# A change to a kernel

A Trainium2 kernel in raw Bass. Each change is traced through the code before it is run; then its result is given, and at the end why.

## The inputs

From the reference program:

~~~python
kernel_name = 'mk_gnn_resnorm_d2_gnn_r32_3bb84b'
~~~

The reference program's inputs, by name, type and shape:

~~~text
x: float32 [256, 768]
src: int32 [4096]
dst: int32 [4096]
L0_gnn_W1: float32 [768, 6144]
L0_gnn_a_src1: float32 [8, 768]
L0_gnn_a_dst1: float32 [8, 768]
L0_gnn_b1: float32 [6144]
L0_gnn_W2: float32 [6144, 768]
L0_gnn_a_src2: float32 [1, 768]
L0_gnn_a_dst2: float32 [1, 768]
L0_gnn_b2: float32 [768]
L1_gnn_W1: float32 [768, 1024]
L1_gnn_a_src1: float32 [4, 256]
L1_gnn_a_dst1: float32 [4, 256]
L1_gnn_b1: float32 [1024]
L1_gnn_g1: float32 [1024]
L1_gnn_be1: float32 [1024]
L1_gnn_Wr1: float32 [768, 1024]
L1_gnn_br1: float32 [1024]
L1_gnn_W2: float32 [1024, 768]
L1_gnn_a_src2: float32 [1, 768]
L1_gnn_a_dst2: float32 [1, 768]
L1_gnn_b2: float32 [768]
L1_gnn_g2: float32 [768]
L1_gnn_be2: float32 [768]
L1_gnn_Wr2: float32 [1024, 768]
L1_gnn_br2: float32 [768]
~~~

## The kernel

This version passes the check below. Parts that the changes do not touch are left out, as marked.

~~~python
from contextlib import ExitStack
import concourse.bass as bass
from concourse import mybir
ALU = mybir.AluOpType
ACT = mybir.ActivationFunctionType
F32 = mybir.dt.float32
F32R = mybir.dt.float32r
BF16 = mybir.dt.bfloat16
I32 = mybir.dt.int32
P = 128
N = 256
NT = N // P
D = 768
KD = D // P
H0 = 8
H1, C1 = 4, 256
HC = H1 * C1
KH = HC // P
E = 4096
ET = E // P
BANK = 512
SLOPE = 0.2
EPS = 1e-5
FAR = -1.0e30
CH = KD
RG = 3
POOL_CH = CH
DVE_CH = CH - POOL_CH
FIRST = 1
PHASES = 2 * H0
A_CONV2, A_GAT1A, A_GAT1B, A_GAT2 = H0, H0 + 1, H0 + 2, H0 + 3
HH = H1 // 2
HW = HH * C1
def block1_plan():
# ... lines 35 to 38 left out
    used0 = CH * PHASES
    def group(what, part, k, width, who, slots, used):
# ... lines 41 to 45 left out
        for m, (slot, need) in enumerate(zip(slots, used)):
# ... lines 47 to 50 left out
            plan.append(dict(what=what, part=part, k=k + m, width=width, raw_group=g, raw_at=m * width,
                             first=m == 0, chunks=len(slots), free=free, full=16 * loads[g],
# ... lines 53 to 56 left out
    slots_w = CH * D // HW
    wide = 4 * KD
    for i in range(0, wide, 3):
        slots, needs = [], []
        for j in range(i, i + 3):
            slots.append(j % slots_w)
            if j < slots_w:
                needs.append(used0 - CH + (HW * (j + 1) - 1) // D + 1)
            else:
                needs.append(used0 + j - slots_w + 1)
        half, k = divmod(i, KD)
        group("W1" if half < 2 else "Wr1", half % 2, k, HW, "dve" if i in (6, 9) else "pool", slots, needs)
    for i in range(0, 2 * KH, 2):
        slots, needs = [], []
        for j in (i, i + 1):
            slot = (j + 4) % CH
            slots.append(slot)
            if j < CH:
# ... lines 75 to 77 left out
            else:
                needs.append(used0 + wide + j - CH + 1)
        group("W2" if i < KH else "Wr2", 0, i % KH, D, "dve" if i in (6, 12) else "pool", slots, needs)
    return plan
def build_gnn(nc, x, src, dst, b0_W1, b0_as1, b0_ad1, b0_b1, b0_W2, b0_as2, b0_ad2, b0_b2,
# ... lines 83 to 85 left out
    wide_chunks = 2 * KD
    ctx = ExitStack()
    with ctx:
        def sb(name, shape, dt=F32):
            return ctx.enter_context(nc.sbuf_tensor(name, shape, dt))
        def sem(name):
            return ctx.enter_context(nc.semaphore(name))
        x_sb = sb("x_sb", [P, NT, D])
        xT_hi = sb("xT_hi", [P, KD, N], F32R)
        xT_lo = sb("xT_lo", [P, KD, N], F32R)
        counts = sb("counts", [P, NT, N])
        far = sb("far", [P, NT, N])
        ident = sb("ident", [P, P])
        zeros = sb("zeros", [P, BANK], BF16)
# ... lines 100 to 105 stand in the diff
        att = sb("att", [P, 2 * HC])
        hs = sb("hs", [P, NT * HC])
        h_hi = sb("h_hi", [P, NT * HC], F32R)
        h_lo = sb("h_lo", [P, NT * HC], F32R)
        pT_hi = sb("pT_hi", [P, H1, NT, N], F32R)
# ... lines 111 to 116 left out
        e2 = sb("e2", [P, H1, NT, N])
        b1_plus = sb("b1_plus", [P, H0 * KD])
        b1_minus = sb("b1_minus", [P, H0 * KD])
        b1_rows = sb("b1_rows", [H0 * KD, P])
# ... lines 121 to 142 left out
        half = sb("half", [P, 1])
        hot_homes = [t.bitcast(BF16) for t in (am[:].rearrange("p a b c -> p (a b c)"),
                                               z[:], rows_hc[:, 0:2, :].rearrange("p a c -> p (a c)"),
                                               rows_hc[:, 2:4, :].rearrange("p a c -> p (a c)"))]
        per_home = ET // len(hot_homes)
# ... lines 148 to 154 stand in the diff
        NAT_AT = [0, 6 * BANK]
        X1T_AT = [3 * BANK, 5 * BANK]
        X1T_PARTS = [4, KD]
        H1_PART = KH // 2
# ... lines 159 to 164 stand in the diff
        chunk_used = sem("chunk_used")
        first_loaded = sem("first_loaded")
        x_loaded = sem("x_loaded")
        b2_loaded = sem("b2_loaded")
        edges_loaded = sem("edges_loaded")
# ... lines 170 to 173 left out
        zeros_set = sem("zeros_set")
        consts = sem("consts")
        iota_ready = sem("iota_ready")
        xT_ps = sem("xT_ps")
# ... lines 178 to 186 stand in the diff
        b1_ready = sem("b1_ready")
        xb_done = sem("xb_done")
        hs_done = sem("hs_done")
        h_lo0_done = sem("h_lo0_done")
# ... lines 191 to 251 left out
        FIRST_PHASE = 0
# ... lines 253 to 258 left out
        def split_hi(eng, p, c, reused=True):
            if p is FIRST_PHASE and c == 0:
                eng.wait_ge(first_loaded, 16)
            elif c % 2 == 0 or p is FIRST_PHASE and c == 1:
                eng.wait_ge(raw_full[c // 2], 16 * p + 16)
            if reused:
                eng.wait_ge(chunk_used, CH * p + c - CH + 1)
            eng.activation(slot_hi(c), raw_chunk(c), ACT.Copy).then_inc(hi_done, 1)
        def lo_count(p, c):
            if c < POOL_CH and not (p is FIRST_PHASE and c < FIRST):
# ... lines 269 to 272 left out
        def split_lo(eng, p, c):
            eng.wait_ge(hi_done, CH * p + c + 1)
            eng.tensor_tensor(slot_lo(c), raw_chunk(c), slot_hi(c).bitcast(F32), ALU.subtract)\
               .then_inc(lo_count(p, c)[0], 1)
        def split_hi1(eng, q):
            if q["first"]:
# ... lines 279 to 326 left out
        def projected(h):
            return CH if isinstance(h, int) and h == 0 else 2 * CH * h
        def late(a):
            return a - H0
        def before_late(a):
            return before(a) - 2 * H0
# ... lines 333 to 342 left out
        def h1T_at(half_at, i):
            return (4 + 2 * i + half_at) * BANK
# ... lines 345 to 352 left out
        WT_AT = [T_AT, 2 * BANK]
# ... lines 354 to 364 left out
        def _(sp):
            w1 = b0_W1.rearrange("(k p) (h c) -> p k h c", p=P, c=D)
            w2 = b0_W2.rearrange("(h k p) c -> p h k c", p=P, k=KD)
# ... lines 368 to 386 left out
            sp.wait_ge(counted, NT)
# ... lines 388 to 391 left out
            with sp.Fori(2, H0) as h:
                load_phase(2 * h - 1, w1_of(h))
                load_phase(2 * h, w2_of(h - 1))
            load_phase(PHASES - 1, w2_of(H0 - 1))
            views = {"W1": b1_W1, "Wr1": b1_Wr1, "W2": b1_W2, "Wr2": b1_Wr2}
            for q in plan:
                if not q["first"]:
# ... lines 399 to 414 left out
        def _(pool):
            pool.memset(half[:, :], -0.5).then_inc(half_set, 1)
            pool.memset(zeros[:, :], 0.0).then_inc(zeros_set, 1)
            pool.memset(ident[:, :], 0.0).then_inc(consts, 1)
            pool.wait_ge(consts, 1)
# ... lines 420 to 425 stand in the diff
                for i in tiles:
                    pool.wait_ge(h_hi_done, 2 * a + i + 1)
                    pool.tensor_tensor(feat(h_lo, a, i), summed(a, i), feat(h_hi, a, i).bitcast(F32),
                                       ALU.subtract).then_inc(h_lo_done, 1)
# ... lines 430 to 438 left out
            for i in range(NT):
                pool.tensor_tensor(x_sb[:, i, :], x_sb[:, i, :], rows_d[:, 3, :], ALU.add).then_inc(xb_done, 1)
            with pool.Fori(1, H0) as h:
                head(h)
            def inverse_root(n, i):
                pool.wait_ge(ve_done, NT * n + i + 1)
                pool.tensor_tensor(rstd[:, i:i + 1], ve[:, i:i + 1], half[:, :], ALU.pow).then_inc(rstd_done, 1)
                if n == 2:
                    pool.wait_ge(rstd_done, NT * n + i + 1)
                    pool.tensor_tensor(rstd[:, i:i + 1], rstd[:, i:i + 1], rz[:, i:i + 1], ALU.mult)\
                        .then_inc(rstd_scaled, 1)
                    pool.wait_ge(rstd_scaled, i + 1)
                if (n, i) in ON_ACT:
                    pool.wait_ge(rstd_done, NT * n + i + 1)
                    pool.wait_ge(minus_mean_done, ON_ACT.index((n, i)) + 1)
                    pool.tensor_tensor(offset[:, i:i + 1], minus_mean[:, i:i + 1], rstd[:, i:i + 1], ALU.mult)\
# ... lines 455 to 478 left out
            pool.tensor_tensor(rows_d[:, 2, :], rows_d[:, 2, :], rows_d[:, 3, :], ALU.add).then_inc(be_added, 1)
# ... lines 480 to 483 left out
            for i in range(NT):
                pool.tensor_tensor(shift(i), x_sb[:, i, :], rows_d[:, 2, :], ALU.add).then_inc(shifted, 1)
# ... lines 486 to 497 left out
            pool.tensor_tensor(y1, y1, rows_d[:, 1, :], ALU.mult).then_inc(scaled, 1)
# ... lines 499 to 501 left out
        def _(act):
            def load_att(n, a_src, a_dst, width, reused=True):
                if reused:
                    act.wait_ge(a_dst_done, 2 * n)
                for half_at, v in ((0, a_src), (1, a_dst)):
                    act.dma_start(att[:, half_at * width:(half_at + 1) * width], v.partition_broadcast(P))\
                       .then_inc(att_loaded, 16)
            def att_row(t, h):
                return t[bass.ds(h, 1), :]
            act.wait_ge(half_set, 1)
            act.activation(rstd[:, 0:1], half[:, :], ACT.Exp)
# ... lines 513 to 528 stand in the diff
                        act.wait_ge(tile0_done, tile0)
                    elif i == 0 or tile0 is not None:
                        act.wait_ge(chunk_used, chunks)
                    act.activation(feat(hs, a, i), source_at(a, i), ACT.Copy).then_inc(hs_done, 1)
            def projected_hi(h):
                act.wait_ge(a_dst_done, 2 * h + 2)
                for i in range(NT):
                    act.activation(feat(h_hi, h, i), source_at(h, i), ACT.Copy).then_inc(h_hi_done, 1)
            def features_hi(a, tiles=range(NT)):
                for i in tiles:
# ... lines 539 to 542 left out
                    act.activation(feat(h_hi, a, i), summed(a, i), ACT.Copy).then_inc(h_hi_done, 1)
            def layer_norm(n, i, to, t):
                act.wait_ge(offset_done, ON_ACT.index((n, i)) + 1)
                act.activation(to, t, ACT.Identity, bias=offset[:, i:i + 1], scale=rstd[:, i:i + 1])\
                   .then_inc(act_normed, 1)
            y = [z[:, i * D:(i + 1) * D] for i in range(NT)]
            def exps(a):
                act.wait_ge(bias_done, 2 * a + 2)
                for k in range(first_head(a), first_head(a) + heads_of(a)):
                    for i in range(NT):
                        c = 2 * k + i
                        act.activation(e1[:, k, i, :], am[:, k, i, :], ACT.Exp, bias=bias1[:, c:c + 1])\
                           .then_inc(exps_done, 1)
                        act.activation(e2[:, k, i, :], am[:, k, i, :], ACT.Exp, bias=bias2[:, c:c + 1],
                                       scale=SLOPE).then_inc(exps_done, 1)
            def exps0(h):
                act.wait_ge(bias_done, 2 * h + 2)
                for i in (1, 0):
                    act.activation(e1[:, 0, i, :], am_at(i), ACT.Exp, bias=bias1[:, i:i + 1]).then_inc(e_done, 1)
                    act.activation(am_at(i), am_at(i), ACT.Exp, bias=bias2[:, i:i + 1], scale=SLOPE)\
                       .then_inc(e_done, 1)
            def weights_hi(a):
                for k in range(heads_of(a)):
                    act.wait_ge(pT_ps, pT_before(a) + k + 1)
                    at = pT_at(a, k)
                    act.activation(pT_hi[:, first_head(a) + k, :, :].rearrange("p j n -> p (j n)"),
                                   ps[:, at:at + 2 * N], ACT.Copy).then_inc(pT_hi_done, 1)
            def weights_tiles_hi(a):
                for i in range(NT):
                    act.wait_ge(wt_ps, tiles_before(a) + i + 1)
                    act.activation(*weights_tile(pT_hi, i), ACT.Copy).then_inc(wt_hi_done, 1)
            def elu(h):
                for q in range(3):
                    act.wait_ge(agg_done, 3 * h + q + 1)
                    for c in range(2):
                        t = 2 * q + c
                        at = elu_at(h, q) + c * N
                        act.activation(z[:, t * N:(t + 1) * N], ps[:, at:at + N], ACT.Relu,
                                       bias=b1_minus[:, bass.ds(KD * h + t, 1)], scale=-1.0).then_inc(elu_relu, 1)
# ... lines 582 to 587 left out
            def elu_hi(h, q):
                act.wait_ge(z_done, 6 * h + 2 * q + 2)
                at = elu_at(h, q)
                act.activation(zT_hi[:, 2 * q:2 * q + 2, :].rearrange("p k n -> p (k n)"),
                               ps[:, at:at + 2 * N], ACT.Copy, bias=-1.0).then_inc(z_hi_done, 1)
            def att_for(h, last=False):
                if last:
                    load_att(h, b0_as2[0:1, :], b0_ad2[0:1, :], D)
                else:
                    load_att(h, att_row(b0_as1, h), att_row(b0_ad1, h), D)
            def softmax_and_elu(h, last=False):
# ... lines 599 to 601 left out
                for c in range(4):
                    split_hi(act, 2 * h + 1, c)
                weights_hi(h)
                for c in (4, 5):
                    split_hi(act, 2 * h + 1, c)
                elu(h)
            def head(h, last=False):
# ... lines 609 to 618 stand in the diff
            split_hi(act, 2, 3)
            weights_hi(0)
            act.wait_ge(b1_ready, 2)
            elu(0)
            split_hi(act, 2, 4)
            split_hi(act, 2, 5)
            softmax_and_elu(1)
            with act.Fori(2, H0 - 1) as h:
                head(h)
            head(H0 - 1, last=True)
            act.wait_ge(xb_done, NT)
            act.dma_start(rows_d[:, 3, :], b1_br2.partition_broadcast(P)).then_inc(rows_loaded, 16)
            def chunks_hi(first, end):
                for q in plan[first:end]:
                    split_hi1(act, q)
            for i in range(NT):
                features_copy(A_CONV2, CH * PHASES, tile0=1, tiles=(i,))
# ... lines 636 to 638 left out
            load_att(A_GAT1A, b1_as1.rearrange("h c -> (h c)"), b1_ad1.rearrange("h c -> (h c)"), HC)
# ... lines 640 to 643 left out
            for i in range(NT):
                for part in range(2):
                    act.wait_ge(x1T_ps, 2 * i + part + 1)
                    act.activation(*x1T_part(xT_hi, i, part), ACT.Copy).then_inc(x1T_hi_done, 1)
            features_copy(A_GAT1A, None, tile0=2, tiles=(0,))
            chunks_hi(9, 14)
            features_copy(A_GAT1A, plan[KD - 1]["n"] + 1, tile0=2, tiles=(1,))
# ... lines 651 to 654 left out
            features_copy(A_GAT1B, plan[2 * KD - 1]["n"] + 1)
# ... lines 656 to 668 left out
            def h1_hi(half_at, i):
                act.wait_ge(h1T_ps, NT * half_at + i + 1)
                act.activation(*h1T_part(zT_hi, half_at, i), ACT.Copy).then_inc(h1T_hi_done, 1)
# ... lines 672 to 681 left out
            features_copy(A_GAT2, plan[4 * KD + KH - 1]["n"] + 1, tile0=3, tiles=(1,))
# ... lines 683 to 690 left out
        def _(pe):
            def pieces(i):
                return ((0, BANK, 0), (BANK, D, BANK)) if i == 0 else ((0, N, D), (N, D, 2 * BANK))
            def product(at, i, lhs_hi, lhs_lo, w_hi, w_lo, start, stop, bank2_wait=None, piece=None):
                last = None
                for n, (a, b) in enumerate(three(lhs_hi, lhs_lo, w_hi, w_lo)):
                    for lo, hi, to in pieces(i) if piece is None else pieces(i)[piece:piece + 1]:
                        if to == 2 * BANK and n == 0 and bank2_wait is not None:
                            pe.wait_ge(*bank2_wait)
                        last = pe.matmul(ps[:, at + to:at + to + hi - lo], a, b[:, lo:hi],
                                         start=start and n == 0 and to != D,
                                         stop=stop and n == PASSES - 1, skip_group_check=True)
# ... lines 703 to 707 left out
            def keep_warm(times, at):
                for _ in range(times):
                    pe.matmul(ps[:, at:at + BANK], zeros[:, 0:P], zeros[:, :], start=True, stop=True)
            def project_chunk(p, h, c, loop=False, at=PROJ):
                chunk(p, c)
                for i in range(NT):
                    by_piece = c == 0 and i == 1 and loop
                    for piece in (0, 1) if by_piece else (None,):
                        wait = (z_lo_done, 3 * h - 2) if by_piece else None
                        last = product(at, i, node_tile(xT_hi, c, i), node_tile(xT_lo, c, i),
                                       slot_hi(c), slot_lo(c), c == 0, c == CH - 1, wait, piece=piece)
# ... lines 719 to 727 left out
            def scores(a):
                pe.wait_ge(a_src_done, before(a) + 2 * heads_of(a))
                for k in range(heads_of(a)):
                    for j in range(NT):
                        c, at = 2 * (first_head(a) + k) + j, s_at(a, k) + j * P
                        last = pe.transpose(ps[:, at:at + P], a_s[:, c:c + 1].to_broadcast([P, P]), ident[:, :])
                last.then_inc(scores_bc, 1)
            def weights(a):
                for k in range(heads_of(a)):
# ... lines 737 to 740 left out
                    t = e2 if scaled_late(a) else am
                    for j in range(NT):
                        for i in range(NT):
                            at = pT_at(a, k) + j * N + i * P
                            last = pe.transpose(ps[:, at:at + P], t[:, first_head(a) + k, i, j * P:(j + 1) * P],
                                                ident[:, :])
                    last.then_inc(pT_ps, 1)
            def weights_tiles(a):
                for i in range(NT):
                    pe.wait_ge(p_done, before(a) + i + 1)
                    for j in range(NT):
                        last = pe.transpose(ps[:, WT_AT[i] + j * P:WT_AT[i] + (j + 1) * P],
                                            e2[:, 0, i, j * P:(j + 1) * P], ident[:, :])
                    last.then_inc(wt_ps, 1)
            def aggregate_T(h):
                pe.wait_ge(h_lo0_done, 2 * h + 2)
                pe.wait_ge(pT_lo_done, h + 1)
                for q in range(3):
                    for c in range(2):
                        ch = (2 * q + c) * P
                        at = elu_at(h, q) + c * N
                        for j in range(NT):
                            f = [feat(t, 0, j)[:, ch:ch + P] for t in (h_hi, h_lo)]
                            for n, (a, b) in enumerate(three(*f, pT_hi[:, 0, j, :], pT_lo[:, 0, j, :])):
                                last = pe.matmul(ps[:, at:at + N], a, b,
                                                 start=c == 0 and j == 0 and n == 0,
                                                 stop=j == NT - 1 and n == PASSES - 1, skip_group_check=True)
                    last.then_inc(agg_done, 1)
            def aggregate(a):
                pe.wait_ge(h_lo_done, 2 * late(a) + 2)
                for i in range(NT):
                    pe.wait_ge(wt_lo_done, tiles_before(a) + i + 1)
                    for j in range(NT):
                        w = [t[:, 0, j, i * P:(i + 1) * P] for t in (pT_hi, pT_lo)]
                        for n, (l, r) in enumerate(three(*w, feat(h_hi, a, j), feat(h_lo, a, j))):
                            for lo, hi in ((0, BANK), (BANK, D)):
# ... lines 777 to 779 left out
            pe.wait_ge(zeros_set, 1)
            keep_warm(8, PROJ)
            pe.wait_ge(consts, 2)
            pe.wait_ge(x_loaded, 16)
# ... lines 784 to 814 stand in the diff
            def clear_acc(b):
                pe.matmul(ps[:, ACC + b * BANK:ACC + (b + 1) * BANK], zeros[:, 0:P], zeros[:, :],
                          start=True, stop=False, skip_group_check=True)
            pe.wait_ge(h_lo0_done, NT)
# ... lines 819 to 823 left out
            def rest_of_head(h):
                for c in range(CH):
# ... lines 826 to 833 left out
            with pe.Fori(2, H0) as h:
                for c in range(CH):
                    project_chunk(2 * h - 1, h, c, loop=True)
                rest_of_head(h)
            def last_accumulate(c, i, piece=None):
                return product(ACC, i, node_tile(zT_hi, c, i), node_tile(zT_lo, c, i), slot_hi(c), slot_lo(c),
                               False, c == CH - 1, piece=piece)
            for c in range(CH):
                if c % 2 == 0:
                    pe.wait_ge(z_lo_done, 3 * (H0 - 1) + c // 2 + 1)
# ... lines 844 to 846 left out
            for c in range(CH):
                last_accumulate(c, 1, piece=1)
            pe.wait_ge(hs_done, 2 * late(A_CONV2) + 1)
            for c in range(CH):
                last_accumulate(c, 1, piece=0).then_inc(chunk_used, 1)
            pe.wait_ge(z_lo_done, 3 * H0)
# ... lines 853 to 861 left out
            def transpose_x1(i):
# ... lines 863 to 866 left out
                for k in range(KD):
                    at = X1T_AT[i] + k * P
                    last = pe.transpose(ps[:, at:at + P], x_sb[:, i, k * P:(k + 1) * P], ident[:, :])
# ... lines 870 to 873 left out
            def wide_product(q, at, tiles=range(NT)):
                pe.wait_ge(lo_by[q["who"]], q["lo"])
                k, w = q["k"], q["ring_at"]
                for i in tiles:
                    to = at + i * HC + q["part"] * HW
                    for n, (a, b) in enumerate(three(node_tile(xT_hi, k, i), node_tile(xT_lo, k, i),
                                                     ring_hi[:, w:w + HW], ring_lo[:, w:w + HW])):
                        last = pe.matmul(ps[:, to:to + HW], a, b, start=k == 0 and n == 0,
                                         stop=k == KD - 1 and n == PASSES - 1)
                if NT - 1 in tiles:
                    last.then_inc(chunk_used, 1)
                elif k == KD - 1:
# ... lines 886 to 891 left out
            w1a, w1b, wr1a, wr1b = (plan[n * KD:(n + 1) * KD] for n in range(4))
# ... lines 893 to 903 left out
            def aggregate_half(a):
                pe.wait_ge(h_lo_done, 2 * late(a) + 2)
                pe.wait_ge(pT_lo_done, pT_before(a) + HH)
                for i in range(NT):
                    for k in range(HH):
                        for j in range(NT):
                            f = [feat(t, a, j)[:, k * C1:(k + 1) * C1] for t in (h_hi, h_lo)]
                            w = [t[:, first_head(a) + k, j, i * P:(i + 1) * P] for t in (pT_hi, pT_lo)]
                            for n, (l, r) in enumerate(three(*w, *f)):
                                to = i * HC + (a - A_GAT1A) * HW + k * C1
                                last = pe.matmul(ps[:, to:to + C1], l, r, start=k == 0 and j == 0 and n == 0,
                                                 stop=j == NT - 1 and n == PASSES - 1, skip_group_check=True)
                    last.then_inc(nat_done, 1)
            for q in wr1a:
# ... lines 918 to 921 left out
                wide_product(q, 4 * BANK)
            def transpose_h1(half_at, i):
                pe.wait_ge(h1_done, NT * half_at + i + 1)
                for k in range(H1_PART):
                    at = h1T_at(half_at, i) + k * P
                    ch = i * HC + (half_at * H1_PART + k) * P
                    last = pe.transpose(ps[:, at:at + P], z[:, ch:ch + P], ident[:, :])
                last.then_inc(h1T_ps, 1)
            for q in wr1b:
# ... lines 931 to 937 left out
                wide_product(q, 4 * BANK)
            w2 = plan[4 * KD:4 * KD + KH]
            wr2 = plan[4 * KD + KH:]
# ... lines 941 to 962 left out
            for q in wr2[:H1_PART]:
                if q["k"] == 1:
                    scores(A_GAT2)
                for i in range(NT):
                    if q["k"] == H1_PART - 1 and i == 1:
                        weights_tiles(A_GAT2)
                    last = narrow_product(q, 3 * BANK, i)
                last.then_inc(chunk_used, 1)
            aggregate(A_GAT2)
            for q in wr2[H1_PART:]:
                last = narrow_product(q, 3 * BANK, 0)
            last.then_inc(tile0_done, 1)
            for q in wr2[H1_PART:]:
                last = narrow_product(q, 3 * BANK, 1, piece=1)
            last.then_inc(own_bank_done, 1)
            pe.wait_ge(r2_added, 1)
            for q in wr2[H1_PART:]:
                narrow_product(q, 3 * BANK, 1, piece=0).then_inc(chunk_used, 1)
        @block.vector
        def _(dve):
# ... lines 983 to 1007 stand in the diff
                junk = (e1, e2)[half_at][:].rearrange("p a b c -> p (a b c)")
                for i in tiles:
                    if half_at == 0 and in_block0(a):
                        dve.wait_ge(chunk_used, projected(a))
                    elif half_at == 0:
                        dve.wait_ge(hs_done, 2 * late(a) + i + 1)
                    of = source_at(a, i) if in_block0(a) else feat(hs, a, i)
                    for k in range(first_head(a), first_head(a) + n):
                        at = (k * NT + i) * w if n > 1 else i * D
                        dve.tensor_tensor_reduce(junk[:, at:at + w],
# ... lines 1018 to 1020 left out
                                                 ALU.mult, ALU.add, t[:, 2 * k + i:2 * k + i + 1])\
                           .then_inc(done, 1)
            def add_b2(i):
                dve.tensor_tensor(summed(A_GAT2, i), feat(hs, A_GAT2, i), rows_d[:, 0, :], ALU.add)\
# ... lines 1025 to 1040 left out
            def maxima(a):
                upto = before(a) + 2 * heads_of(a)
                first = first_head(a)
                small = slice(2 * first, 2 * (first + heads_of(a)))
                dve.wait_ge(a_dst_done, upto)
                dve.wait_ge(scores_bc, a + 1)
                dve.tensor_scalar(a_d2[:, small], a_d[:, small], SLOPE, None, ALU.mult)
                for k in range(heads_of(a)):
                    for i in range(NT):
                        c = 2 * (first + k) + i
                        dve.tensor_tensor_reduce(am[:, first + k, i, :], ps[:, s_at(a, k):s_at(a, k) + N],
                                                 far[:, i, :], 1.0, -3.0e38, ALU.add, ALU.max, mx[:, c:c + 1])\
                           .then_inc(masked, 1)
                dve.wait_ge(masked, upto)
                dve.tensor_tensor(zc[:, small], mx[:, small], a_d[:, small], ALU.add).then_inc(top_done, 1)
                dve.wait_ge(top_done, late(a) + 1)
                dve.scalar_tensor_tensor(mm[:, small], zc[:, small], SLOPE, zc[:, small], ALU.mult, ALU.max)\
# ... lines 1058 to 1061 left out
            def normalise(a):
                def greater(g, k, i):
                    dve.wait_ge(exps_done, 2 * before_late(a) + 4 * k + 2 * (i + 1))
                    dve.tensor_tensor(e1[:, g, i, :], e1[:, g, i, :], e2[:, g, i, :], ALU.max)\
                       .then_inc(emax_done, 1)
                by_tile = heads_of(a) == 1
                for k in range(heads_of(a)):
# ... lines 1069 to 1071 left out
                    for i in range(NT):
# ... lines 1073 to 1076 left out
                        dve.scalar_tensor_tensor(e2[:, g, i, :], e1[:, g, i, :], 1.0, counts[:, i, :], ALU.mult,
                                                 ALU.mult, accum_out=zsum[:, c:c + 1]).then_inc(p_done, 1)
# ... lines 1079 to 1084 left out
            def masked_maxima(h):
                for i in range(NT):
                    dve.tensor_tensor_reduce(am_at(i), ps[:, S_AT:S_AT + N], far[:, i, :], 1.0, -3.0e38,
                                             ALU.add, ALU.max, ps[:, TOP_AT + i:TOP_AT + i + 1]).then_inc(masked, 1)
# ... lines 1089 to 1092 left out
                dve.scalar_tensor_tensor(cap1[:, :], top, -SLOPE, d, ALU.mult, ALU.add).then_inc(cap_done, 1)
                dve.scalar_tensor_tensor(cap2[:, :], top, -1.0, d, ALU.mult, ALU.subtract).then_inc(cap_done, 1)
                dve.wait_ge(cap_done, 2 * h + 2)
                dve.scalar_tensor_tensor(bias1[:, 0:NT], top, -1.0, cap1[:, :], ALU.mult, ALU.min)\
                   .then_inc(bias_done, 1)
                dve.scalar_tensor_tensor(bias2[:, 0:NT], top, -SLOPE, cap2[:, :], ALU.mult, ALU.min)\
# ... lines 1099 to 1104 left out
            def normalised(h):
                for n, i in enumerate((1, 0)):
# ... lines 1107 to 1109 left out
                    dve.scalar_tensor_tensor(am_at(i), am_at(i), 1.0, counts[:, i, :], ALU.mult, ALU.mult,
# ... lines 1111 to 1113 left out
                for i in range(NT):
                    dve.tensor_scalar(am[:, 0, i, :], am_at(i), rz[:, i:i + 1], None, ALU.mult)\
# ... lines 1116 to 1128 left out
            def weights_tiles_lo(a):
                for i in range(NT):
                    dve.wait_ge(wt_hi_done, tiles_before(a) + i + 1)
                    to, transposed = weights_tile(pT_lo, i)
                    dve.tensor_tensor(to, transposed, weights_tile(pT_hi, i)[0].bitcast(F32), ALU.subtract)\
# ... lines 1134 to 1139 stand in the diff
                        at = elu_at(h, q) + c * N
# ... lines 1141 to 1148 stand in the diff
                at = elu_at(h, q)
                hi = zT_hi[:, 2 * q:2 * q + 2, :].rearrange("p k n -> p (k n)")
                dve.scalar_tensor_tensor(zT_lo[:, 2 * q:2 * q + 2, :].rearrange("p k n -> p (k n)"),
# ... lines 1152 to 1166 stand in the diff
                masked_maxima(h)
                projected_lo(h)
                normalised(h)
                weights_lo(h)
                elu(h)
            dve.wait_ge(scores_bc, 1)
# ... lines 1173 to 1178 left out
            with dve.Fori(2, H0) as h:
                softmax_and_elu(h)
            def layer_mean(n, i, parts):
# ... lines 1182 to 1184 left out
                if (n, i) in ON_ACT:
                    dve.tensor_scalar(minus_mean[:, i:i + 1], mv[:, i, 0:1], -1.0, None, ALU.mult)\
                       .then_inc(minus_mean_done, 1)
                if n == 2:
                    dve.tensor_scalar(ve[:, i:i + 1], mv[:, i, 1:2], rz2[:, i:i + 1], EPS, ALU.mult, ALU.add)\
                       .then_inc(ve_done, 1)
                else:
                    dve.tensor_scalar(ve[:, i:i + 1], mv[:, i, 1:2], EPS, None, ALU.add).then_inc(ve_done, 1)
# ... lines 1193 to 1211 left out
            for i in range(NT):
                dve.wait_ge(nat_done, i + 1)
                dve.scalar_tensor_tensor(y[i], ps[:, NAT_AT[i]:NAT_AT[i] + D], rz[:, i:i + 1], x_sb[:, i, :],
                                         ALU.mult, ALU.add).then_inc(biased, 1)
# ... lines 1216 to 1218 left out
            dve.tensor_scalar(x_sb[:, 1, :], y[1], mv[:, 1, 0:1], rstd[:, 1:2], ALU.subtract, ALU.mult)\
# ... lines 1220 to 1228 left out
            def residual(half_at):
                dve.wait_ge(chunk_used, plan[(3 + half_at) * KD - 1]["n"] + 1)
                dve.wait_ge(h_lo_done, 2 * late(A_GAT1A + half_at) + 2)
                for i in range(NT):
                    at = 4 * BANK + i * HC + half_at * HW
                    dve.tensor_tensor(hs[:, at - 4 * BANK:at - 4 * BANK + HW], ps[:, at:at + HW],
                                      rows_hc[:, 3, columns(half_at)], ALU.add).then_inc(r_added, 1)
# ... lines 1236 to 1246 left out
            def biased_half(half_at, i):
                a = A_GAT1A + half_at
                dve.wait_ge(nat_done, 2 * NT + i + 1 - NT * (1 - half_at))
                for k in range(first_head(a), first_head(a) + HH):
                    dve.scalar_tensor_tensor(y1[i][:, k * C1:(k + 1) * C1],
                                             ps[:, i * HC + k * C1:i * HC + (k + 1) * C1],
                                             rz[:, 2 * k + i:2 * k + i + 1], rows_hc[:, 0, k * C1:(k + 1) * C1],
                                             ALU.mult, ALU.add).then_inc(biased, 1)
# ... lines 1255 to 1262 left out
            def h1_half(half_at, i):
                cols, n = columns(half_at), NT * half_at + i + 1
                t = y1[i][:, cols]
                dve.scalar_tensor_tensor(t, t, mv[:, i, 0:1], rows_hc[:, 1, cols],
                                         ALU.subtract, ALU.mult).then_inc(norm1, 1)
                dve.wait_ge(norm1, n)
                dve.wait_ge(rstd_done, NT + i + 1)
                dve.scalar_tensor_tensor(t, t, rstd[:, i:i + 1], rows_hc[:, 2, cols],
                                         ALU.mult, ALU.add).then_inc(norm2, 1)
# ... lines 1272 to 1274 left out
                dve.scalar_tensor_tensor(t, t, 0.0, hs[:, at:at + HW], ALU.max, ALU.add).then_inc(h1_done, 1)
# ... lines 1276 to 1302 left out
            dve.tensor_tensor(rz2[:, :], rz[:, 0:NT], rz[:, 0:NT], ALU.mult).then_inc(rz2_done, 1)
# ... lines 1304 to 1310 left out
            for i in range(NT):
# ... lines 1312 to 1319 left out
                else:
                    dve.wait_ge(scaled, 1)
                    dve.tensor_tensor(y[i], y[i], shift(i), ALU.add).then_inc(norm2, 1)
# ... lines 1323 to 1342 left out
            for cols in OUT_HALVES:
                dve.tensor_scalar(x_sb[:, 1, cols], y[1][:, cols], mv[:, 1, 0:1], rstd[:, 1:2],
                                  ALU.subtract, ALU.mult).then_inc(out_ready, 1)
# ... lines 1346 to 1363 left out
~~~

## The check

Each version is built for the chip and then run in the instruction-level simulator with its race detector on. The run must end, and the outputs must be finite and agree with the reference within bounds. A version can fail by a data race, a semaphore race, a deadlock, NaN or inf, wrong values, a read of memory that it has not written, or a refusal by the build. The simulator fills memory that was never written with NaN and refuses most reads of bytes that still belong to an earlier tile.

## Change 1, to the kernel above

~~~diff
--- before.py
+++ after.py
@@ -100,6 +100,8 @@
         iota = sb("iota", [P, N], BF16)
         edges = sb("edges", [P, 2, ET], I32)
         edges_f = sb("edges_f", [P, 2, ET])
+        self_i = sb("self_i", [P, NT], I32)
+        self_f = sb("self_f", [P, NT])
         raw = sb("raw", [P, RG, 2 * D])
         ring_hi = sb("ring_hi", [P, CH * D], F32R)
         ring_lo = sb("ring_lo", [P, CH * D], F32R)
@@ -148,7 +150,13 @@
         def hot(t, which):
             at = ((t % per_home) * 2 + which) * N
             return hot_homes[t // per_home][:, at:at + N]
+        spare = e2[:].rearrange("p a b c -> p (a b c)")[:, NT * D:].bitcast(BF16)
+        self_home = spare[:, 0:NT * N]
+        ident_b = spare[:, NT * N:NT * N + P]
+        def ramp(t):
+            return hot(t, 0) if t < ET else self_home[:, (t - ET) * N:(t - ET + 1) * N]
         iota_i = hs[:, 0:N].bitcast(I32)
+        ramp_sum = hs[:, N:(1 + NT) * N]
         ps = ctx.enter_context(nc.psum_tensor("ps", [P, 8 * BANK], F32))
         PROJ, ACC = 0, 3 * BANK
         S_AT, T_AT = 6 * BANK, 7 * BANK
@@ -159,6 +167,12 @@
         ELU_AT = [2 * BANK, 6 * BANK, 7 * BANK]
         AM_AT = [T_AT, S_AT + N]
         TOP_AT = T_AT + N
+        XT_AT = 0
+        B1_AT = 6 * BANK
+        COUNT_AT = [6 * BANK, 6 * BANK + N]
+        iota_ps = ps[:, T_AT:T_AT + N]
+        ACT_RAMPS = 20
+        COUNT_HALF = 16
         raw_full = [sem(f"raw_full{g}") for g in range(RG)]
         hi_done = sem("hi_done")
         lo_by = {"pool": sem("lo_pool"), "dve": sem("lo_dve")}
@@ -178,9 +192,18 @@
         xT_hi_done = sem("xT_hi_done")
         xT_lo_done = sem("xT_lo_done")
         edges_cast = sem("edges_cast")
+        iota_cast = sem("iota_cast")
+        self_ready = sem("self_ready")
+        self_cast = sem("self_cast")
+        ident_cast = sem("ident_cast")
+        ramp_biased = sem("ramp_biased")
         hot_done = sem("hot_done")
+        ramp_act_done = sem("ramp_act_done")
+        ramp_dve_done = sem("ramp_dve_done")
         counted = sem("counted")
-        counts_copied = sem("counts_copied")
+        ramps_copied = sem("ramps_copied")
+        bends_done = sem("bends_done")
+        edge_counts_done = sem("edge_counts_done")
         counts_done = sem("counts_done")
         far_done = sem("far_done")
         b1_ps = sem("b1_ps")
@@ -420,6 +443,7 @@
             pool.affine_select(out=ident[:, :], in_=ident[:, :], compare_op=ALU.not_equal, fill=1.0,
                                base=0, pattern=[[-1, P]], channel_multiplier=1).then_inc(consts, 1)
             pool.iota(iota_i, pattern=[[1, N]], base=0, channel_multiplier=0).then_inc(iota_ready, 1)
+            pool.iota(self_i[:, :], pattern=[[-P, NT]], base=1, channel_multiplier=-1).then_inc(self_ready, 1)
             for c in range(FIRST, POOL_CH):
                 split_lo(pool, FIRST_PHASE, c)
             def features_lo(a, tiles=range(NT)):
@@ -513,16 +537,30 @@
             act.dma_start(edges[:, 0, :], src.rearrange("(p t) -> p t", p=P)).then_inc(edges_loaded, 16)
             act.dma_start(edges[:, 1, :], dst.rearrange("(p t) -> p t", p=P)).then_inc(edges_loaded, 16)
             act.dma_start(b1_rows[:, :], b0_b1.rearrange("(t p) -> t p", p=P)).then_inc(b1_loaded, 16)
-            load_att(0, b0_as1[0:1, :], b0_ad1[0:1, :], D, reused=False)
+            def ramps(first, end):
+                for t in range(first, end):
+                    bias = edges_f[:, 0, t:t + 1] if t < ET else self_f[:, t - ET:t - ET + 1]
+                    act.activation(ramp(t), iota[:, :], ACT.Relu, bias=bias).then_inc(ramp_act_done, 1)
             for b in range(3):
                 act.wait_ge(xT_ps, b + 1)
                 act.activation(xT_hi[:, 2 * b:2 * b + 2, :].rearrange("p k n -> p (k n)"),
-                               ps[:, (5 + b) * BANK:(6 + b) * BANK], ACT.Copy).then_inc(xT_hi_done, 1)
+                               ps[:, XT_AT + b * BANK:XT_AT + (b + 1) * BANK], ACT.Copy).then_inc(xT_hi_done, 1)
                 if b == 0:
                     split_hi(act, FIRST_PHASE, 0, reused=False)
-            for c in range(1, CH):
-                split_hi(act, FIRST_PHASE, c, reused=False)
+            load_att(0, b0_as1[0:1, :], b0_ad1[0:1, :], D, reused=False)
+            split_hi(act, FIRST_PHASE, 1, reused=False)
+            act.wait_ge(iota_cast, 2)
+            act.wait_ge(self_cast, 1)
+            ramps(ET, ET + NT)
+            act.wait_ge(ramp_biased, 1)
+            ramps(0, 6)
+            split_hi(act, FIRST_PHASE, 2, reused=False)
+            split_hi(act, FIRST_PHASE, 3, reused=False)
+            ramps(6, 10)
+            split_hi(act, FIRST_PHASE, 4, reused=False)
+            split_hi(act, FIRST_PHASE, 5, reused=False)
             act.dma_start(rows_d[:, 3, :], b0_b2.partition_broadcast(P)).then_inc(b2_loaded, 16)
+            ramps(10, 16)
             def features_copy(a, chunks, tile0=None, tiles=range(NT)):
                 for i in tiles:
                     if i == 0 and tile0 is not None:
@@ -609,10 +647,15 @@
                 for c in range(CH):
                     split_hi(act, 2 * h, c)
                 softmax_and_elu(h, last)
-            for c in range(CH):
+            for c in (0, 1):
+                split_hi(act, 1, c)
+            ramps(16, ACT_RAMPS)
+            for c in range(2, CH):
                 split_hi(act, 1, c)
             projected_hi(0)
             att_for(1)
+            act.wait_ge(counted, NT)
+            act.activation(ramp_sum, ps[:, COUNT_AT[0]:COUNT_AT[0] + NT * N], ACT.Copy).then_inc(ramps_copied, 1)
             for c in (0, 1, 2):
                 split_hi(act, 2, c)
             exps0(0)
@@ -784,31 +827,43 @@
             for b in range(3):
                 for k in (2 * b, 2 * b + 1):
                     for i in range(NT):
-                        at = 5 * BANK + k * N + i * P
+                        at = XT_AT + k * N + i * P
                         last = pe.transpose(ps[:, at:at + P], x_sb[:, i, k * P:(k + 1) * P], ident[:, :])
                 last.then_inc(xT_ps, 1)
             pe.wait_ge(b1_loaded, 16)
-            pe.transpose(ps[:, BANK:BANK + H0 * KD], b1_rows[:, :], ident[0:H0 * KD, 0:H0 * KD])\
+            pe.transpose(ps[:, B1_AT:B1_AT + H0 * KD], b1_rows[:, :], ident[0:H0 * KD, 0:H0 * KD])\
               .then_inc(b1_ps, 1)
             for c in range(CH):
                 if c % 2 == 0:
                     pe.wait_ge(xT_lo_done, c // 2 + 1)
                 project_chunk(FIRST_PHASE, 0, c, at=ACC)
-            def count_edges():
+            def count_edges(first, end):
+                for t in range(first, end):
+                    pe.wait_ge(hot_done, t + 1)
+                    if t < ACT_RAMPS:
+                        pe.wait_ge(ramp_act_done, NT + t + 1)
+                    else:
+                        pe.wait_ge(ramp_dve_done, t - ACT_RAMPS + 1)
+                    for i in range(NT):
+                        last = pe.matmul(ps[:, COUNT_AT[i]:COUNT_AT[i] + N], hot(t, 1)[:, i * P:(i + 1) * P],
+                                         ramp(t), start=t == 0 and i == 0, stop=t == ET - 1, skip_group_check=True)
+                        if t == ET - 1:
+                            last.then_inc(counted, 1)
+            def count_loops():
+                pe.wait_ge(ident_cast, 1)
+                pe.wait_ge(ramp_act_done, NT)
                 for i in range(NT):
-                    for t in range(ET):
-                        if i == 0 and t % per_home == 0:
-                            pe.wait_ge(hot_done, 2 * (t + per_home))
-                        last = pe.matmul(ps[:, (6 + i) * BANK:(6 + i) * BANK + N], hot(t, 1)[:, i * P:(i + 1) * P],
-                                         hot(t, 0), start=t == 0, stop=t == ET - 1)
-                    last.then_inc(counted, 1)
+                    pe.matmul(ps[:, COUNT_AT[i]:COUNT_AT[i] + N], ident_b, ramp(ET + i),
+                              start=False, stop=False, skip_group_check=True)
             for c in range(CH):
-                if c == 0:
+                if c == 2:
                     pe.wait_ge(b1_ready, 2)
-                if c == 2:
-                    count_edges()
+                    count_edges(0, COUNT_HALF)
                 if c == 3:
-                    pe.wait_ge(counts_copied, 2)
+                    count_loops()
+                    count_edges(COUNT_HALF, ET)
+                if c == 4:
+                    pe.wait_ge(counts_done, 1)
                     scores(0)
                 project_chunk(1, 1, c)
             weights(0)
@@ -983,25 +1038,37 @@
             def input_lo(b):
                 dve.wait_ge(xT_hi_done, b + 1)
                 dve.tensor_tensor(xT_lo[:, 2 * b:2 * b + 2, :].rearrange("p k n -> p (k n)"),
-                                  ps[:, (5 + b) * BANK:(6 + b) * BANK],
+                                  ps[:, XT_AT + b * BANK:XT_AT + (b + 1) * BANK],
                                   xT_hi[:, 2 * b:2 * b + 2, :].rearrange("p k n -> p (k n)").bitcast(F32),
                                   ALU.subtract).then_inc(xT_lo_done, 1)
             dve.wait_ge(iota_ready, 1)
-            dve.tensor_copy(iota[:, :], iota_i).then_inc(edges_cast, 1)
+            dve.tensor_copy(iota_ps, iota_i).then_inc(iota_cast, 1)
+            dve.tensor_copy(iota[:, :], iota_i).then_inc(iota_cast, 1)
+            dve.wait_ge(self_ready, 1)
+            dve.tensor_copy(self_f[:, :], self_i[:, :]).then_inc(self_cast, 1)
+            dve.wait_ge(consts, 2)
+            dve.tensor_copy(ident_b, ident[:, :]).then_inc(ident_cast, 1)
+            dve.wait_ge(edges_loaded, 32)
+            dve.tensor_copy(edges_f[:, :, :], edges[:, :, :]).then_inc(edges_cast, 1)
+            dve.wait_ge(edges_cast, 1)
+            dve.tensor_scalar(edges_f[:, 0, :], edges_f[:, 0, :], -1.0, 1.0, ALU.mult, ALU.add)\
+               .then_inc(ramp_biased, 1)
             input_lo(0)
             split_lo(dve, FIRST_PHASE, 0)
             input_lo(1)
             input_lo(2)
-            dve.wait_ge(edges_loaded, 32)
-            dve.tensor_copy(edges_f[:, :, :], edges[:, :, :]).then_inc(edges_cast, 1)
             dve.wait_ge(b1_ps, 1)
-            dve.tensor_scalar(b1_plus[:, :], ps[:, BANK:BANK + H0 * KD], 1.0, None, ALU.add).then_inc(b1_ready, 1)
-            dve.tensor_scalar(b1_minus[:, :], ps[:, BANK:BANK + H0 * KD], -1.0, None, ALU.mult).then_inc(b1_ready, 1)
-            dve.wait_ge(edges_cast, 2)
+            dve.tensor_scalar(b1_plus[:, :], ps[:, B1_AT:B1_AT + H0 * KD], 1.0, None, ALU.add).then_inc(b1_ready, 1)
+            dve.tensor_scalar(b1_minus[:, :], ps[:, B1_AT:B1_AT + H0 * KD], -1.0, None, ALU.mult)\
+               .then_inc(b1_ready, 1)
+            dve.wait_ge(iota_cast, 1)
+            dve.wait_ge(ramp_biased, 1)
             for t in range(ET):
-                for which in range(2):
-                    dve.tensor_scalar(hot(t, which), iota[:, :], edges_f[:, which, t:t + 1], None,
-                                      ALU.is_equal).then_inc(hot_done, 1)
+                dve.tensor_scalar(hot(t, 1), iota_ps, edges_f[:, 1, t:t + 1], None, ALU.is_equal)\
+                   .then_inc(hot_done, 1)
+                if t >= ACT_RAMPS:
+                    dve.tensor_scalar(ramp(t), iota_ps, edges_f[:, 0, t:t + 1], 0.0, ALU.add, ALU.max)\
+                       .then_inc(ramp_dve_done, 1)
             def dots(a, t, half_at, done, tiles=range(NT)):
                 n = heads_of(a)
                 w, row = (C1, HC) if n > 1 else (D, D)
@@ -1134,6 +1201,8 @@
                        .then_inc(wt_lo_done, 1)
             def elu(h):
                 for q in range(3):
+                    if q >= 1:
+                        elu_lo(h, q - 1)
                     dve.wait_ge(elu_exp, 3 * h + q + 1)
                     for c in range(2):
                         t = 2 * q + c
@@ -1141,8 +1210,6 @@
                         dve.scalar_tensor_tensor(ps[:, at:at + N], ps[:, at:at + N],
                                                  b1_plus[:, bass.ds(KD * h + t, 1)], z[:, t * N:(t + 1) * N],
                                                  ALU.add, ALU.max).then_inc(z_done, 1)
-                    if q >= 1:
-                        elu_lo(h, q - 1)
                 elu_lo(h, 2)
             def elu_lo(h, q):
                 dve.wait_ge(z_hi_done, 3 * h + q + 1)
@@ -1152,15 +1219,17 @@
                                          ps[:, at:at + 2 * N], -1.0, hi.bitcast(F32), ALU.add, ALU.subtract)\
                    .then_inc(z_lo_done, 1)
             both_dots(0)
-            for i in range(NT):
-                dve.wait_ge(counted, i + 1)
-                dve.tensor_copy(counts[:, i, :], ps[:, (6 + i) * BANK:(6 + i) * BANK + N]).then_inc(counts_copied, 1)
-            dve.wait_ge(counts_copied, NT)
-            for i in range(NT):
-                loops = counts[:, i, i * P:(i + 1) * P]
-                dve.tensor_tensor(loops, loops, ident[:, :], ALU.add).then_inc(counts_done, 1)
-            dve.wait_ge(counts_done, NT)
-            dve.tensor_scalar(far[:, :, :], counts[:, :, :], 0.0, FAR, ALU.is_equal, ALU.mult).then_inc(far_done, 1)
+            bank = ps[:, COUNT_AT[0]:COUNT_AT[0] + NT * N].rearrange("p (i n) -> p i n", n=N)
+            sums = ramp_sum.rearrange("p (i n) -> p i n", n=N)
+            dve.wait_ge(ramps_copied, 1)
+            dve.scalar_tensor_tensor(bank[:, :, 1:N], sums[:, :, 0:N - 1], -2.0, bank[:, :, 1:N],
+                                     ALU.mult, ALU.add).then_inc(bends_done, 1)
+            dve.wait_ge(bends_done, 1)
+            dve.tensor_tensor(bank[:, :, 2:N], bank[:, :, 2:N], sums[:, :, 0:N - 2], ALU.add)\
+               .then_inc(edge_counts_done, 1)
+            dve.wait_ge(edge_counts_done, 1)
+            dve.tensor_scalar(far[:, :, :], bank, 0.0, FAR, ALU.is_equal, ALU.mult).then_inc(far_done, 1)
+            dve.tensor_copy(counts[:, :, :], bank).then_inc(counts_done, 1)
             dve.wait_ge(far_done, 1)
             def softmax_and_elu(h):
                 dots0(h)
~~~

### Trace

1. Inventory, in diff order.
   - New SBUF tensors `self_i` and `self_f`, 8 bytes per partition each.
   - New views: `spare` over the tail of `e2`, `self_home`, `ident_b`, `ramp(t)`, and `ramp_sum` on `hs[:, N:3N]`.
   - PSUM homes: `XT_AT` banks 0-2, `B1_AT` bank 6, `COUNT_AT` two halves of bank 6, `iota_ps` bank 7.
   - Semaphores: nine new ones plus `edge_counts_done`; `counts_copied` goes away.
   - Pool: one more iota.
   - ACT: ramps spread between the splits, `load_att(0)` moved, and a copy of the sums after `counted`.
   - PE: transposes moved, counting split over c==2 and c==3, `scores(0)` moved to c==4.
   - DVE: early casts, the one-hot loop, the difference step, and `elu_lo` moved ahead of the next `elu_exp` wait.

2. Does a ramp reproduce a one-hot row? `ramp_biased` turns `edges_f[:, 0, :]` into 1-src, so r[n] = max(n+1-src, 0). For src=5: r[4]=0, r[5]=1, r[6]=2. The second difference is 1 at n=5 and 2-2=0 at n=6. At the edge, src=0 gives r[0]=1, kept untouched. Column 1 becomes 2-2·1=0, and column 2 becomes 3-4+1=0. `bank[:, :, 1:N]` takes -2 times `sums[0:N-1]` and `bank[:, :, 2:N]` takes `sums[0:N-2]`, which matches per tile i. For src=255 only r[255]=1.

3. Rounding: the largest ramp value is 256 (src=0, n=255). BF16 holds integers to 256 exactly, and iota stops at 255. Sums reach at most 4096·256 = 1,048,576 plus the loop, below 2^24. Exact.

4. Self loops: `pattern=[[-P, NT]], base=1, channel_multiplier=-1` gives 1-p-128i. `ident_b` as stationary passes row p of `ramp(ET+i)` to row p of tile i, so the bend is at column 128i+p. That is the old diagonal `i * P:(i + 1) * P`.

5. Homes. `am`, as [P,4,2,256], has 2048 fp32 = 4096 bf16. Four homes give `per_home`=8, and 8·2·256=4096. Ramp and one-hot of the same t are adjacent, disjoint halves. `spare` begins at `e2` element 1536 and has 512 fp32 = 1024 bf16: 512 for `self_home`, 128 for `ident_b`. Does junk from dots reach it? In block 0, `at = i * D` with width 768 ends at 1536. Disjoint.

6. First reads on ACT. `ramps(ET, ET + NT)` follows `act.wait_ge(iota_cast, 2)` and `self_cast` 1; `iota` is DVE's second increment. `ramps(0, 6)` follows `ramp_biased` 1. `edges_f` is cast, waited on by `edges_cast` 1, then rewritten in place. DVE's loop has its own `ramp_biased` wait. `ident_b` follows `consts` 2.

7. Count waits. ACT order is 2 self ramps, then 0-5, 6-9, 10-15, 16-19, so t=0 needs 3, t=15 needs 18, t=19 needs 22: `NT + t + 1` fits. DVE does t=20..31, needing 1..12. `hot_done` is one per t, reaching 32. `counted` rises once for each i at t=31, total 2.

8. Written bits in bank 6. The b1 transpose set bits earlier. Start is only at t=0, i=0. The PSUM page of the Trainium skill states that such a matmul clears the bits over the whole 2 KiB bank on the written quadrants. M is 128, so all four are cleared. The i=1 half then overwrites at t=0 and adds afterwards; `count_loops` uses start=False midway and adds to both halves. Interleaved projections use banks 0-2 and do not clear bank 6.

9. Bank conflicts.
   - Transposes: b=0,1,2 land in banks 0,1,2, as k·256 gives b·512. `keep_warm` on bank 0 is earlier PE work.
   - Phase 0 goes to ACC: banks 3-5. Phase 1 overwrites banks 0-2 only after PE waited `xT_lo_done` 3, and each of those follows `xT_hi_done`. Both readers are finished.
   - Bank 6: b1 transpose, DVE reads, then `pe.wait_ge(b1_ready, 2)` before counting. After `counted`, ACT copies, DVE waits `ramps_copied`, and PE waits `counts_done` before `scores(0)`. Serial.
   - Does far's read of bank 6 finish before `counts_done`? It is an earlier instruction in DVE's queue, which the PSUM page gives as strict FIFO, and the copy that increments is behind it.
   - Bank 7: `iota_ps` is read until the loop ends; printed PE work before `scores(0)` touches banks 0-6 only. `scores(0)` is behind `counts_done`, later than the loop on DVE.

10. Operand legality: both difference instructions take one PSUM input, the other from `hs`, and write fp32 to PSUM at the same addresses as the PSUM input. The `bends_done` and `edge_counts_done` waits separate them. The bf16 one-hots go to SBUF. A pointer scalar with an immediate is accepted, as `ve` already uses.

11. Question: the `counts` copy comes after far, and DVE waits only `far_done`. Can `normalised` read stale `counts`? DVE waits `scores_bc` 1, which comes from PE's `scores(0)`, which waited `counts_done` 1. The path is complete.

12. Deadlock by hand. DVE's early waits are Pool constants and the edge DMAs issued on ACT before any wait on DVE, so `ramp_biased` arrives. PE phase 0 needs ACT's six splits, interleaved with ramps 0-9, none waiting on PE beyond `xT_ps`. `split_hi(1, c)` waits `chunk_used` c+1, given by phase 0. PE at c==2 needs ACT count 18, reached before phase 1 splits; at c==3 it needs 22, after split(1,1), which needs only `chunk_used` 2. ACT then needs `a_dst_done` 2 from `both_dots(0)`, which needs `chunk_used` 6 and `att`. The DVE one-hot loop before it waits on nothing from PE. Then `counted` comes, since PE passes chunk 2 with splits already made. ACT copies, DVE subtracts, PE scores. ACT's `split_hi(2, 2)` needs `chunk_used` 9, given by chunk 2.

13. `counted` now also follows chunk 2 of phase 1. Could `sp.wait_ge(counted, NT)` hold back its load? The loads of phases 1 and 2 are in omitted lines. The printed loop after the wait starts at phase 3, and four lines stand between; where phase 1 is loaded is not printed, so no cycle is shown. Pool's phase 1 splitting order is also left out.

14. `elu` reordering. For q=1 DVE now waits `z_hi_done` 3h+1 first. `elu_hi(h, 0)` waits `z_done` 6h+2, both increments issued at q=0. At q=2, `elu_hi(h, 1)` waits 6h+4, issued at q=1. Neither needs the postponed work. ACT's exp, placed in omitted lines, feeds `elu_exp`; `elu_hi(h, q-1)` needs no later DVE product in either placement. `z_lo_done` keeps its order and total. The `zT_lo` write still follows ACT's `zT_hi` write through `z_hi_done`, itself behind `agg_done` of this head.

15. `ramp_sum` reuse: `features_copy(A_CONV2)` writes `hs` much later on ACT, after ACT waited `bias_done`, which DVE raises after reading the sums. `rows_hc` loads behind `counted` follow the last PE read, which follows every ramp write there. Space grows by 16 bytes of payload; no sum can be formed.

16. Weighing: arithmetic, bits, homes and counts close. The riskiest new access is `scores(0)` overwriting bank 6 beside the DVE reads, closed by `pe.wait_ge(counts_done, 1)`. Remaining doubt is the unseen load order around `counted`. The forecast is a pass.

Verdict before the run: it passes the check (chance of passing: 87 in 100).

### Result

The version passed the check. It also gave the right result on a Trainium2 chip.

## Why change 1 passed

A near version failed with a data race:

~~~text
PsumBankConflict: PSUM bank conflict (core 0): Activation READ(ps) and the earlier PE WRITE(ps) both use PSUM bank 6, partitions 0-31, and nothing orders them: the earlier instruction is PE instruction #195 and engine Activation is only synchronized with PE instructions through #194.
Prior Instruction I-1285 :  PE Matmult out=[dt.float32@ps_set+3328:[[4096, 128], [1, 256]]] in=[dt.bfloat16@rows_hc_set+7680:[[8192, 128], [1, 256]], dt.bfloat16@rows_hc_set+8064:[[8192, 128], [1, 128]]] start_tensor_calc=False stop_tensor_calc=True tile_size=(128, 128) tile_position=(0, 0)  update:S[counted]++1
[cut]
~~~

From that version to this one (the hunks that bear on the fault; 2 others are left out):

~~~diff
--- before.py
+++ after.py
@@ -655,12 +655,6 @@
             projected_hi(0)
             att_for(1)
-            for i in range(NT):
-                act.wait_ge(counted, i + 1)
-                act.activation(ramp_sum[:, i * N:(i + 1) * N], ps[:, COUNT_AT[i]:COUNT_AT[i] + N], ACT.Copy)\
-                   .then_inc(ramps_copied, 1)
-            for i in range(NT):
-                act.wait_ge(edge_counts_done, i + 1)
-                act.activation(counts[:, i, :], ps[:, COUNT_AT[i]:COUNT_AT[i] + N], ACT.Copy)\
-                   .then_inc(counts_done, 1)
+            act.wait_ge(counted, NT)
+            act.activation(ramp_sum, ps[:, COUNT_AT[0]:COUNT_AT[0] + NT * N], ACT.Copy).then_inc(ramps_copied, 1)
             for c in (0, 1, 2):
                 split_hi(act, 2, c)
~~~

Both count tiles share PSUM bank 6: `COUNT_AT = [6 * BANK, 6 * BANK + N]`. PE raises `counted` once per tile at t=31, first for i=0, then for i=1. A reader released at 1 can therefore meet PE's last write in the same bank. The passing version holds ACT with `act.wait_ge(counted, NT)`, so both matmuls are complete before one copy reads both halves.

The near version waited `counted, i + 1` and read half 0 after the first increment. The message names that pair: the PE write is at `ps_set+3328`, which is 6·512+256, the i=1 half, and it carries `update:S[counted]++1`. It is PE #195, while Activation is synchronized only through #194. The columns are disjoint, but the bank and partitions are the same.

The deciding rule is in the message and in the PSUM skill page: two engines must be ordered per bank × quadrant, not per address. The page reports a hardware error and wrong reads for overlapping accesses on trn2.

Likely, and not run separately, the near ACT copy of `counts` after `edge_counts_done, i + 1` was exposed in the same way to DVE's work on the other half. The passing version has no such ACT copy.

The trace in hindsight. Step 9 decided it, with "After `counted`, ACT copies", and step 7 supplied "total 2". Neither says that a wait of 1 would fail although the halves are disjoint, and step 16 names `scores(0)` as the riskiest access instead.

Step 9's claim for far's read leans on "strict FIFO", which is queue order; the page does not thereby state completion order.

Steps 13 and 14 rest partly on left-out lines, as they say. Step 15's "`rows_hc` loads behind `counted`" rests on left-out lines without saying so. The pass settles in the simulator the load-order doubt of step 13, and the chip run gave the right result.

To carry over. When two accumulators are packed into one PSUM bank on the same partitions, check that every wait before another engine's first access covers the last write to the whole bank, not only to the half being read, or that the later writes to the bank wait for that access.
